# A change to a kernel

A Trainium2 kernel in raw Bass. Each change is traced through the code before it is run; then its result is given, and at the end why.

## The inputs

The reference program's inputs, by name, type and shape:

~~~text
x: float32 [1, 512, 512]
ctx_1024: float32 [1, 8192, 512]
L0_xattn_Wq: float32 [512, 512]
L0_xattn_bq: float32 [512]
L0_xattn_Wk: float32 [512, 512]
L0_xattn_bk: float32 [512]
L0_xattn_Wv: float32 [512, 512]
L0_xattn_bv: float32 [512]
L0_xattn_Wo: float32 [512, 512]
L0_xattn_bo: float32 [512]
L0_attn_W_qkv: float32 [512, 1536]
L0_attn_qn_w: float32 [512]
L0_attn_kn_w: float32 [512]
L0_attn_W_out: float32 [512, 512]
L0_attn_b_out: float32 [512]
L0_ffn_Wr: float32 [512, 8]
L0_ffn_router_bias: float32 [8]
L0_ffn_Wg: float32 [4, 512, 256]
L0_ffn_Wu: float32 [4, 512, 256]
L0_ffn_Wd: float32 [4, 256, 512]
L0_ffn_conv_w: float32 [4, 1, 512]
L0_ffn_conv_b: float32 [512]
~~~

## The kernel

This version passes the check below. Parts that the changes do not touch are left out, as marked.

~~~python
from contextlib import ExitStack
import concourse.bass as bass
from concourse import mybir
ALU = mybir.AluOpType
ACT = mybir.ActivationFunctionType
AX = mybir.AxisListType
F32 = mybir.dt.float32
F32R = mybir.dt.float32r
P = 128
D = 512
C = D // P
T = 512
TT = T // P
KEYS = 8192
KB = 512
NB = KEYS // KB
KC = KB // P
STEPS = NB * TT
GROUP = 2 * TT
GROUPS = STEPS // GROUP
HALF = T // 2
# ... lines 22 to 29 left out
E = 8
EM = 4
HID = 256
# ... lines 33 to 39 stand in the diff
PIECE = C * HID
PIECES = [("g", 0), ("u", 0), ("g", 1), ("u", 1), ("d", 0), ("g", 2), ("u", 2), ("d", 1), ("g", 3), ("u", 3),
          ("d", 2), ("d", 3)]
COLS = {}
NCOLS = 0
for _name, _n in (("bq", C), ("bk", C), ("bv", C), ("qn", C), ("conv_b", C), ("conv_w", C * TAPS), ("wr", C * E)):
    COLS[_name] = NCOLS
# ... lines 47 to 49 left out
def perceiver_block(nc, x, ctx_t, ctx_n, wq_t, wk_in, wv_t, wo_t, wqkv_in, wout_in, pieces, cols_in, rows_in, out):
    with ExitStack() as stack:
        def sb(name, shape, dt=F32, on=stack):
            return on.enter_context(nc.sbuf_tensor(name, shape, dt))
        def sem(name):
            return stack.enter_context(nc.semaphore(name))
        bank = stack.enter_context(nc.psum_tensor("bank", [P, 8, 512], F32))
        ident = sb("ident", [P, P])
        cols = sb("cols", [P, NCOLS])
        rows = sb("rows", [P, NROWS])
        xs = sb("xs", [P, TT, D])
        xn = sb("xn", [P, TT, D])
        stats = sb("stats", [P, TT, 6])
        mv = sb("mv", [P, TT, 2])
# ... lines 64 to 69 stand in the diff
        def col(name, i):
            a = COLS[name] + i
            return cols[:, a:a + 1]
# ... lines 73 to 75 left out
        def at(kib, name, shape, dt=F32):
            size = 4
            for n in shape[1:]:
                size *= n
            assert kib * 1024 + size <= ARENA * 1024
            return nc.alloc_sbuf_tensor_at(name, shape, dt, offset=base + int(kib * 1024))
        def parts(kib, name, shape):
            size = 4
            for n in shape[1:]:
                size *= n
            return at(kib, name + "_h", shape, F32R), at(kib + size / 1024, name + "_l", shape, F32R)
        xT = parts(0, "xT", [P, C, T])
        wq = parts(16, "wq", [P, C, D])
        wk = parts(32, "wk", [P, C, D])
# ... lines 90 to 97 stand in the diff
        wo = parts(32, "wo", [P, C, D])
        qk = parts(48, "qk", [P, C, T])
        raw_t = [at(64 + 8 * b, f"raw_t{b}", [P, C, KB]) for b in range(2)]
        raw_n = [at(80 + 8 * b, f"raw_n{b}", [P, KC, D]) for b in range(2)]
        ct = [parts(96 + 16 * b, f"ct{b}", [P, C, KB]) for b in range(2)]
        cn = [parts(128 + 16 * b, f"cn{b}", [P, KC, D]) for b in range(2)]
        probs = [at(160 + 2 * b, f"probs{b}", [P, KB]) for b in range(2)]
        pt = [parts(164 + 4 * b, f"pt{b}", [P, KC, P]) for b in range(2)]
        acc = xn
        small = at(175.5, "small", [P, 11 * TT])
# ... lines 108 to 110 left out
        block_max, neg_max, exp_bias, key_bias, alpha, row_sum, den, inv_den = (stat(n) for n in range(2, 10))
        kvmask = at(172.5, "kvmask", [P, VW])
        lower = at(173.25, "lower", [P, E, E])
        wr = parts(175.6875, "wr", [P, C, E])
        wqkv = [ct[0], cn[0], ct[1]]
        wout = cn[1]
        vT = parts(48, "vT", [P, C, T])
        square = at(48, "square", [P, D])
        qs = at(64, "qs", [P, TT, D])
        ks = at(72, "ks", [P, TT, D])
        vs = at(80, "vs", [P, TT, C, VW])
        qrT = at(160, "qrT", [P, C, T])
        kv = at(168.25, "kv", [P, C, VW])
        heads = qs
        late = at(62, "late", [P, 512])
# ... lines 126 to 138 left out
        sig = late_stat(160, TT, E)
# ... lines 140 to 146 left out
        piece_raw = [at(176 + 4 * b, f"piece_raw{b}", [P, PIECE]) for b in range(2)]
        piece = [parts(k, f"piece{n}", [P, PIECE]) for n, k in enumerate((16, 24, 32, 40, 96, 104, 112, 120, 128, 136, 144, 152))]
        order = {(kind, e): n for n, (kind, e) in enumerate(PIECES)}
        xf = at(160, "xf", [P, C, PAD + T])
        score_rows = at(168.25, "score_rows", [E, T])
        above = at(170.25, "above", [P, TT, E, E])
        tied = at(171.25, "tied", [P, TT, E, E])
        conv = at(48, "conv", [P, C, T])
        relu_x = at(56, "relu_x", [P, 2, D])
        hid = [parts(64 + 4 * b, f"hid{b}", [P, T]) for b in range(3)]
        hid_full = [at(76 + 2 * b, f"hid_full{b}", [P, T]) for b in range(2)]
        act_g = [at(80 + 2 * b, f"act_g{b}", [P, T]) for b in range(2)]
        x_loaded = [sem(f"x_loaded{t}") for t in range(TT)]
        cols_loaded = sem("cols_loaded")
# ... lines 161 to 169 left out
        wq_ready = sem("wq_ready")
        wk_high = sem("wk_high")
        wk_ready = sem("wk_ready")
        wvo_high = sem("wvo_high")
        wvo_ready = sem("wvo_ready")
# ... lines 175 to 180 stand in the diff
        ln_step = sem("ln_step")
        var_ready = sem("var_ready")
        std_ready = sem("std_ready")
# ... lines 184 to 186 left out
        xh_ready = sem("xh_ready")
        xl_ready = sem("xl_ready")
        xf_ready = sem("xf_ready")
# ... lines 190 to 197 stand in the diff
        qk_psum = sem("qk_psum")
        qkh_ready = sem("qkh_ready")
        qkl_ready = sem("qkl_ready")
        keyb_psum = sem("keyb_psum")
        init_done = sem("init_done")
# ... lines 203 to 235 left out
        qrT_ready = sem("qrT_ready")
        kv_psum = sem("kv_psum")
        kv_ready = sem("kv_ready")
# ... lines 239 to 246 left out
        route_step = sem("route_step")
        scoreT_psum = sem("scoreT_psum")
        cw_ready = sem("cw_ready")
# ... lines 250 to 262 left out
        def wait(eng, s, n):
            if isinstance(n, int) and n <= 0:
                return
            eng.wait_ge(s, n)
        def over_steps(eng, step):
# ... lines 268 to 272 left out
            for u in range(GROUP):
                step(STEPS - GROUP + u, u, last=True)
        block = stack.enter_context(nc.Block())
        @block.sync
        def _(sp):
# ... lines 278 to 282 left out
            sp.dma_start(cols[:], cols_in).then_inc(cols_loaded, 16)
            sp.dma_start(wk_raw[:], wk_in).then_inc(wk_loaded, 16)
            for b in range(2):
                sp.dma_start(raw_t[b][:], ctx_t[b]).then_inc(raw_loaded[b], 16)
                sp.dma_start(raw_n[b][:], ctx_n[b]).then_inc(raw_loaded[b], 16)
# ... lines 288 to 293 left out
            with sp.Fori(1, NB // 2) as g:
                for b in range(2):
                    sp.wait_ge(ctxl_ready, g * (2 * TT) + (b - 1) * TT)
                    sp.dma_start(raw_t[b][:], ctx_t[bass.ds(g * 2 + b, 1)].rearrange("a p c k -> (a p) c k")).then_inc(raw_loaded[b], 16)
                    sp.dma_start(raw_n[b][:], ctx_n[bass.ds(g * 2 + b, 1)].rearrange("a p c k -> (a p) c k")).then_inc(raw_loaded[b], 16)
            for b in range(2):
                sp.wait_ge(ctxl_ready, (NB - 1 + b) * TT)
                sp.dma_start(raw_t[b][:], wqkv_in[2 * b]).then_inc(raw_loaded[b], 16)
                sp.dma_start(raw_n[b][:], wqkv_in[1] if b == 0 else wout_in).then_inc(raw_loaded[b], 16)
# ... lines 303 to 310 left out
        def _(pool):
            pool.memset(ident[:], 0.0).then_inc(ident_ready, 1)
            pool.wait_ge(ident_ready, 1)
            pool.affine_select(out=ident[:], in_=ident[:], compare_op=ALU.not_equal, fill=1.0, base=0,
                               pattern=[[-1, P]], channel_multiplier=1).then_inc(ident_ready, 1)
            for e in range(C):
                pool.wait_ge(wq_high, e + 1)
# ... lines 318 to 327 stand in the diff
            pool.tensor_tensor(wr[1][:].rearrange("p c e -> p (c e)"), cols[:, a:a + C * E],
                               wr[0][:].rearrange("p c e -> p (c e)").bitcast(F32), ALU.subtract).then_inc(wr_ready, 1)
            pool.wait_ge(xnT_psum, TT)
# ... lines 331 to 333 left out
            for t in range(TT):
                pool.tensor_tensor(xs[:, t, :], xs[:, t, :], row("bo"), ALU.add).then_inc(bo_added, 1)
            pool.wait_ge(qk_psum, 2 * C)
            for n, (raw, w, loaded) in enumerate(((wv_raw, wv, wv_loaded), (wo_raw, wo, wo_loaded))):
# ... lines 338 to 340 left out
                pool.tensor_tensor(w[1][:], raw[:], w[0][:].bitcast(F32), ALU.subtract).then_inc(wvo_ready, 1)
# ... lines 342 to 358 left out
            def split_piece(n):
# ... lines 360 to 362 left out
                pool.tensor_tensor(piece[n][1][:], piece_raw[n % 2][:], piece[n][0][:].bitcast(F32),
                                   ALU.subtract).then_inc(piece_ready, 1)
# ... lines 365 to 368 left out
            for t in range(TT):
                pool.tensor_tensor(xs[:, t, :], xs[:, t, :], row("b_out"), ALU.add).then_inc(bout_added, 1)
# ... lines 371 to 382 left out
        XT_BANKS = (0, 1, 2, 3)
        Q_BANKS = ((4, 5, 6, 7), (0, 1, 2, 3))
# ... lines 385 to 387 left out
        X1_BANKS = (6, 7, 0, 1)
        KQV_BANKS = (2, 3, 4, 5, 6, 7)
        QT_BANKS = (0, 1)
        KV_BANKS = (2, 3, 4, 5)
        LA_BANKS = (6, 0, 2, 4)
        HEAD_BANKS = (6, 7, 0, 1)
        X2_BANKS = (4, 5, 6, 7)
        MASKS = 2 + 2 * HG + E - 1
        @block.scalar
        def _(act):
            def std_of(n):
                t = n % TT
                act.wait_ge(var_ready, n + 1)
                act.activation(std[:, t:t + 1], var[:, t:t + 1], ACT.Sqrt).then_inc(std_ready, 1)
            def high_xT(n, banks):
                t = n % TT
                act.wait_ge(xnT_psum, n + 1)
                act.copy(xT[0][:, :, t * P:(t + 1) * P],
                         bank[:, banks[t], :].rearrange("p (c t) -> p c t", c=C)).then_inc(xh_ready, 1)
            def apply_of(n):
                t = n % TT
                act.wait_ge(shift_ready, n + 1)
                act.activation(xn[:, t, :], xs[:, t, :], ACT.Identity, bias=shift[:, t:t + 1],
                               scale=rstd[:, t:t + 1]).then_inc(xn_ready, 1)
# ... lines 412 to 443 stand in the diff
                act.copy(qk[0][:, c, h:h + HALF], bank[:, Q_BANKS[n // C][c], h:h + HALF]).then_inc(qkh_ready, 1)
            def step(i, u, last=False):
                if not (isinstance(i, int) and i == 0):
# ... lines 447 to 449 left out
                    act.copy(pt[b][0][:], bank[:, 2 + b, :].rearrange("p (c k) -> p c k", c=KC)).then_inc(pth_ready, 1)
                if isinstance(i, int) and i >= STEPS:
# ... lines 452 to 458 left out
                next_high(i, t, 1 - m)
            def next_high(i, t, nb):
                if t == 0:
                    act.wait_ge(raw_loaded[nb], (i + TT - nb * TT) * 4 + 32)
                if t < 2:
                    wait(act, s_done, i - t)
                    act.copy(ct[nb][0][:, 2 * t:2 * t + 2, :], raw_t[nb][:, 2 * t:2 * t + 2, :]).then_inc(ctxh_ready, 1)
                else:
                    v = 2 * (t - 2)
                    wait(act, pv_done, i - t)
                    act.copy(cn[nb][0][:, v:v + 2, :], raw_n[nb][:, v:v + 2, :]).then_inc(ctxh_ready, 1)
            over_steps(act, step)
            step(STEPS, 0, last=True)
            act.wait_ge(wvo_ready, 2)
            high_xT(TT + 0, ON_BANKS)
            high_xT(TT + 1, ON_BANKS)
            next_high(STEPS, 0, 1)
            high_xT(TT + 2, ON_BANKS)
            high_xT(TT + 3, ON_BANKS)
            next_high(STEPS + 1, 1, 1)
            for n in range(2 * C):
                c, h = n % C, n // C * HALF
# ... lines 481 to 493 stand in the diff
                act.activation(rms[:, t, s:s + 1], rms[:, t, s:s + 1], ACT.Sqrt).then_inc(rms_ready, 1)
            def square_of(t, s, done):
                act.wait_ge(done, t + 1)
# ... lines 497 to 500 left out
            def queries(t):
                act.wait_ge(qsT_psum, t + 1)
                for c in range(C):
                    ins = act.activation(qrT[:, c, t * P:(t + 1) * P], bank[:, QT_BANKS[t % 2], c * P:(c + 1) * P],
                                         ACT.Relu, scale=col("qn", c))
                ins.then_inc(qrT_ready, 1)
            for t in range(TT):
# ... lines 508 to 513 left out
                act.copy(vs[:, t, :, 0:P],
                         bank[:, KQV_BANKS[(3 * t + 2) % 6], :].rearrange("p (c k) -> p c k", c=C)).then_inc(v_ready, 1)
                if t < 2:
                    high_xT(2 * TT + t + 2, X1_BANKS)
# ... lines 518 to 541 stand in the diff
                wait(act, down_psum, (m - 2) * TT)
                act.copy(hid[m % 3][0][:], hid_full[m % 2][:]).then_inc(hidh_ready, 1)
            act.wait_ge(route_psum, 2)
            act.activation(score_rows[:], bank[0:E, 4, :], ACT.Sigmoid).then_inc(sig_ready, 1)
            for m in range(M):
# ... lines 547 to 551 left out
                if 2 <= m < 2 + TT:
                    t = m - 2
                    act.wait_ge(cw_ready, 1)
# ... lines 555 to 558 left out
        def _(dve):
            lnc = [0]
            def ln_chain(ins):
                ins.then_inc(ln_step, 1)
                lnc[0] += 1
                dve.wait_ge(ln_step, lnc[0])
            def ln_stats(n):
# ... lines 566 to 568 left out
                dve.tensor_scalar(var[:, t:t + 1], mv[:, t, 1:2], LN_EPS, None, ALU.add).then_inc(var_ready, 1)
            def ln_scale(n):
# ... lines 571 to 573 left out
                dve.tensor_scalar(shift[:, t:t + 1], mv[:, t, 0:1], rstd[:, t:t + 1], -1.0, ALU.mult,
                                  ALU.mult).then_inc(shift_ready, 1)
            def low_xT(n, banks):
                t = n % TT
                dve.wait_ge(xh_ready, n + 1)
# ... lines 579 to 591 stand in the diff
                v = 2 * (t % 2)
# ... lines 593 to 621 stand in the diff
                    t, b = (u - 3) % TT, (u - 3) % 2
                    dve.wait_ge(pv_done, i - 2)
                    dve.wait_ge(alpha_ready, i - 2)
                    wait(dve, den_done, i - 3)
                    dve.scalar_tensor_tensor(out=acc[:, t, :], in0=acc[:, t, :], scalar=alpha[:, t:t + 1],
                                             in1=bank[:, 4 + b, :], op0=ALU.mult, op1=ALU.add).then_inc(acc_done, 1)
                    dve.scalar_tensor_tensor(out=den[:, t:t + 1], in0=den[:, t:t + 1], scalar=alpha[:, t:t + 1],
                                             in1=row_sum[:, t:t + 1], op0=ALU.mult, op1=ALU.add).then_inc(den_done, 1)
                    if last and i - 3 >= STEPS - TT:
                        dve.wait_ge(den_done, i - 2)
                        dve.reciprocal(inv_den[:, t:t + 1], den[:, t:t + 1]).then_inc(inv_ready, 1)
                        dve.wait_ge(inv_ready, t + 1)
# ... lines 634 to 640 stand in the diff
                    dve.reduce_max(block_max[:, t:t + 1], bank[:, b, :], AX.X).then_inc(max_step, 1)
                    dve.wait_ge(max_step, i * 2 + 1)
                    dve.tensor_scalar(run_max[:, 1 - m, t:t + 1], block_max[:, t:t + 1], key_bias[:, t:t + 1],
                                      run_max[:, m, t:t + 1], ALU.add, ALU.max).then_inc(max_step, 1)
                    dve.wait_ge(max_step, i * 2 + 2)
# ... lines 646 to 651 stand in the diff
                    dve.tensor_tensor(pt[b][1][:], bank[:, 2 + b, :].rearrange("p (c k) -> p c k", c=KC),
                                      pt[b][0][:].bitcast(F32), ALU.subtract).then_inc(ptl_ready, 1)
            over_steps(dve, step)
            step(STEPS, 0, last=True)
            low_xT(TT + 0, ON_BANKS)
            split_low(TT - 1, 0, STEPS + TT - 1)
            step(STEPS + 1, 1, last=True)
            low_xT(TT + 1, ON_BANKS)
            step(STEPS + 2, 2, last=True)
            low_xT(TT + 2, ON_BANKS)
            split_low(0, 1, STEPS + TT)
            low_xT(TT + 3, ON_BANKS)
            for n in range(2 * C):
                c, h = n % C, n // C * HALF
                dve.wait_ge(vTh_ready, n + 1)
# ... lines 667 to 676 stand in the diff
                dve.tensor_tensor(xs[:, t, :], xs[:, t, :], bank[:, Y_BANKS[t], :], ALU.add).then_inc(x1_ready, 1)
                dve.wait_ge(x1_ready, t + 1)
                ln_stats(TT + t)
                ln_scale(TT + t)
                if t >= 2:
                    low_xT(2 * TT + t - 2, X1_BANKS)
            def over_rms(t, s):
                n = 2 * t + s
                dve.wait_ge(q_ssq, n + 1)
                dve.tensor_scalar(rms[:, t, s:s + 1], ssq[:, t, s:s + 1], 1.0 / D, RMS_EPS, ALU.mult,
                                  ALU.add).then_inc(ms_ready, 1)
                dve.wait_ge(rms_ready, n + 1)
                dve.reciprocal(rrms[:, t, s:s + 1], rms[:, t, s:s + 1]).then_inc(rrms_ready, 1)
            for t in range(TT):
                over_rms(t, 0)
                dve.wait_ge(rrms_ready, 2 * t + 1)
                dve.scalar_tensor_tensor(out=ks[:, t, :], in0=bank[:, KQV_BANKS[3 * t % 6], :], scalar=rrms[:, t, 0:1],
                                         in1=row("kn"), op0=ALU.mult, op1=ALU.mult).then_inc(kw_ready, 1)
# ... lines 695 to 697 left out
                if t < 2:
                    low_xT(2 * TT + t + 2, X1_BANKS)
            dve.wait_ge(masks_ready, MASKS)
            for c in range(C):
                dve.wait_ge(kv_psum, c + 1)
                dve.tensor_tensor(kv[:, c, :], bank[:, KV_BANKS[c], 0:VW], kvmask[:], ALU.mult).then_inc(kv_ready, 1)
            for t in range(TT):
                dve.wait_ge(la_psum, t + 1)
                la = bank[:, LA_BANKS[t]:LA_BANKS[t] + 2, 0:2 * VW].rearrange("p b (g w) -> p b g w", g=2)
                dve.tensor_scalar(norm[:, t].rearrange("p (b g) h -> p b g h", b=2), la[:, :, :, P:VW], DEN_EPS, None,
                                  ALU.add).then_inc(norm_ready, 1)
# ... lines 709 to 711 left out
                for b in range(2):
                    ins = dve.tensor_tensor(
                        heads[:, t, b * 2 * P:(b + 1) * 2 * P].rearrange("p (g h e) -> p g h e", g=2, h=HG),
                        la[:, b, :, 0:P].rearrange("p g (h e) -> p g h e", h=HG),
                        rnorm[:, t, 2 * b:2 * b + 2, :].unsqueeze(3).to_broadcast([P, 2, HG, DH]), ALU.mult)
# ... lines 717 to 723 stand in the diff
                dve.tensor_tensor(xs[:, t, :], xs[:, t, :], bank[:, HEAD_BANKS[t], :], ALU.add).then_inc(x2_ready, 1)
# ... lines 725 to 730 stand in the diff
            low_xT(4 * TT + 2, X2_BANKS)
            low_xT(4 * TT + 3, X2_BANKS)
            rc = [0]
            def route(ins):
                ins.then_inc(route_step, 1)
                rc[0] += 1
                dve.wait_ge(route_step, rc[0])
# ... lines 738 to 744 stand in the diff
                    others = biased[:, t, :].unsqueeze(1).to_broadcast([P, E, E])
                    dve.tensor_tensor(above[:, t], others, mine, ALU.is_gt)
                    ins = dve.tensor_tensor(tied[:, t], others, mine, ALU.is_equal)
                route(ins)
                route(dve.tensor_tensor(tied[:], tied[:], lower[:].unsqueeze(1).to_broadcast([P, TT, E, E]), ALU.mult))
                route(dve.tensor_tensor(above[:], above[:], tied[:], ALU.add))
                route(dve.reduce_sum(rank[:], above[:], AX.X))
                route(dve.scalar_tensor_tensor(out=gate[:], in0=rank[:], scalar=1.5, in1=sig[:], op0=ALU.is_lt, op1=ALU.mult))
                route(dve.reduce_sum(gsum[:], gate[:], AX.X))
                route(dve.tensor_scalar(gsum[:], gsum[:], TOP_EPS, None, ALU.add))
                route(dve.reciprocal(grec[:], gsum[:]))
                dve.tensor_tensor(cw[:], gate[:], grec[:].unsqueeze(2).to_broadcast([P, TT, E]), ALU.mult).then_inc(cw_ready, 1)
                dve.wait_ge(cw_ready, 1)
                route(dve.tensor_tensor(cw_id[:], cw[:, :, 4], cw[:, :, 6], ALU.add))
            def experts(m):
# ... lines 760 to 762 left out
                dve.tensor_tensor(hid_full[m % 2][:], act_g[m % 2][:], bank[:, 2 + m % 2, :], ALU.mult).then_inc(hid_full_ready, 1)
            def low_hid(m):
                dve.wait_ge(hidh_ready, m + 1)
                dve.tensor_tensor(hid[m % 3][1][:], hid_full[m % 2][:], hid[m % 3][0][:].bitcast(F32),
                                  ALU.subtract).then_inc(hid_ready, 1)
            terms = [0]
            last_term = [0] * TT
            def add_term(t, in0, scalar):
                wait(dve, xs_added, last_term[t])
                if scalar is None:
                    ins = dve.tensor_tensor(xs[:, t, :], xs[:, t, :], in0, ALU.add)
                else:
                    ins = dve.scalar_tensor_tensor(out=xs[:, t, :], in0=in0, scalar=scalar, in1=xs[:, t, :],
                                                   op0=ALU.mult, op1=ALU.add)
                ins.then_inc(xs_added, 1)
# ... lines 778 to 784 left out
            def conv_chain(ins):
                ins.then_inc(conv_step, 1)
# ... lines 787 to 790 left out
            for m in range(M):
# ... lines 792 to 803 left out
                if 2 <= m < 2 + C:
                    c = m - 2
                    def tap(j):
                        return cols[:, COLS["conv_w"] + c * TAPS + j:COLS["conv_w"] + c * TAPS + j + 1]
                    conv_chain(dve.tensor_scalar(conv[:, c, :], xf[:, c, 0:T], tap(0), col("conv_b", c), ALU.mult, ALU.add))
                    for j in range(1, TAPS):
                        ins = dve.scalar_tensor_tensor(out=conv[:, c, :], in0=xf[:, c, j:j + T], scalar=tap(j),
                                                       in1=conv[:, c, :], op0=ALU.mult, op1=ALU.add)
                        if j < TAPS - 1:
                            conv_chain(ins)
                    ins.then_inc(conv_ready, 1)
# ... lines 815 to 819 left out
            for t in range(TT):
                dve.wait_ge(down_psum, (M - 1) * TT + t + 1)
                wait(dve, xs_added, last_term[t])
                dve.scalar_tensor_tensor(out=xs[:, t, :], in0=bank[:, 4 + t, :], scalar=cw[:, t, EM - 1:EM],
                                         in1=xs[:, t, :], op0=ALU.mult, op1=ALU.add).then_inc(out_ready, 1)
        @block.tensor
        def _(pe):
            def transpose_tile(src, t, dst):
                for c in range(C):
                    ins = pe.transpose(bank[:, dst, c * P:(c + 1) * P], src[:, t, c * P:(c + 1) * P], ident[:])
                return ins
            def project(dst, lhs, rhs, starts=True, stops=True, cols=slice(0, 512), rows=slice(0, P)):
                n = len(lhs)
                for c in range(n):
                    (a_h, a_l), (b_h, b_l) = lhs[c], rhs[c]
                    for k, (a, b) in enumerate(((a_h, b_h), (a_h, b_l), (a_l, b_h))):
                        ins = pe.matmul(bank[rows, dst, cols], a, b, start=(starts and c == 0 and k == 0),
                                        stop=(stops and c == n - 1 and k == 2))
                return ins
            def cut(w, c, a, b):
                return w[0][:, c, a:b], w[1][:, c, a:b]
            pe.wait_ge(ident_ready, 2)
            for n in range(WARM):
                pe.matmul(bank[:, 7, 0:P], ident[:], ident[:], start=True, stop=True)
            def transpose_x(t):
                pe.wait_ge(xn_ready, t + 1)
                transpose_tile(xn, t, XT_BANKS[t]).then_inc(xnT_psum, 1)
            def q_half(h, e):
                pe.wait_ge(xl_ready, 2 * (h + 1))
                pe.wait_ge(wq_ready, e + 1)
                part = slice(h * HALF, (h + 1) * HALF)
                project(Q_BANKS[h][e], [cut(wq, e, c * P, (c + 1) * P) for c in range(C)],
                        [cut(xT, c, part.start, part.stop) for c in range(C)], cols=part).then_inc(q_psum, 1)
# ... lines 853 to 862 left out
            pe.wait_ge(wk_ready, 1)
            for h in range(2):
                pe.wait_ge(qTl_ready, (h + 1) * C)
                part = slice(h * HALF, (h + 1) * HALF)
# ... lines 867 to 884 stand in the diff
                wait(pe, ptl_ready, i - 1)
                for c in range(KC):
                    ins = pe.transpose(bank[:, 2 + b, c * P:(c + 1) * P], probs[b][:, c * P:(c + 1) * P], ident[:])
                ins.then_inc(t_done, 1)
            def weighted_sums(i, u):
# ... lines 890 to 894 left out
                ins = project(4 + b, [cut(pt[b], c, 0, P) for c in range(KC)],
                              [cut(cn[m], c, 0, D) for c in range(KC)])
                ins.then_inc(pv_done, 1)
            def step(i, u, last=False):
                if not (isinstance(i, int) and i >= STEPS):
                    scores(i, u)
                if not (isinstance(i, int) and (i < 1 or i > STEPS)):
                    transposes(i - 1, (u - 1) % GROUP)
                if not (isinstance(i, int) and i < 2):
# ... lines 904 to 908 left out
            def v_half(h, e):
                pe.wait_ge(xl_ready, TT + 2 * (h + 1))
                part = slice(h * HALF, (h + 1) * HALF)
                project(V_BANKS[h][e], [cut(wv, c, e * P, (e + 1) * P) for c in range(C)],
                        [cut(xT, c, part.start, part.stop) for c in range(C)], cols=part).then_inc(v_psum, 1)
            transposes(STEPS - 1, GROUP - 1)
            transpose_output(0)
            weighted_sums(STEPS - 2, GROUP - 2)
            transpose_output(1)
            weighted_sums(STEPS - 1, GROUP - 1)
            transpose_output(2)
            pe.wait_ge(ptl_ready, STEPS)
# ... lines 921 to 923 left out
            pe.wait_ge(acc_done, STEPS)
# ... lines 925 to 928 left out
            def transpose_x1(t):
                pe.wait_ge(xn_ready, 2 * TT + t + 1)
                transpose_tile(xn, t, X1_BANKS[t]).then_inc(xnT_psum, 1)
            for t in range(TT):
# ... lines 933 to 935 left out
                project(Y_BANKS[t], [cut(vT, e, t * P, (t + 1) * P) for e in range(C)],
                        [cut(wo, e, 0, D) for e in range(C)]).then_inc(y_psum, 1)
            transpose_x1(1)
            def transpose_q(t):
                pe.wait_ge(qs_ready, t + 1)
                wait(pe, qrT_ready, t - 1)
                for c in range(C):
                    ins = pe.transpose(bank[:, QT_BANKS[t % 2], c * P:(c + 1) * P], qs[:, t, c * P:(c + 1) * P], ident[:])
                ins.then_inc(qsT_psum, 1)
            pe.wait_ge(ctxl_ready, (NB + 2) * TT)
            for t in range(TT):
                pe.wait_ge(xl_ready, 2 * TT + t + 1)
                for s, (w, done) in enumerate(((wqkv[1], k2_psum), (wqkv[0], q2_psum), (wqkv[2], v2_psum))):
# ... lines 949 to 955 left out
                    project(KQV_BANKS[n % 6], [cut(xT, c, t * P, (t + 1) * P) for c in range(C)],
                            [cut(w, c, 0, D) for c in range(C)]).then_inc(done, 1)
# ... lines 958 to 969 left out
            pe.wait_ge(pads_ready, 1)
            for c in range(C):
                for t in range(TT):
# ... lines 973 to 985 stand in the diff
            def transpose_x2(t):
# ... lines 987 to 998 stand in the diff
                    transpose_heads(t + 2)
            def route_half(h):
                pe.wait_ge(xf_ready, 1)
                pe.wait_ge(xl_ready, 4 * TT + 2 * (h + 1))
                pe.wait_ge(wr_ready, 1)
                part = slice(h * HALF, (h + 1) * HALF)
                project(4, [cut(wr, c, 0, E) for c in range(C)], [cut(xT, c, part.start, part.stop) for c in range(C)],
                        cols=part, rows=slice(0, E)).then_inc(route_psum, 1)
            def expert(kind, e, chunks):
                return [w[:].rearrange("p (c n) -> p c n", c=chunks) for w in piece[order[kind, e]]]
            def up(m, part=slice(0, T)):
                e, i = m // IC, m % IC
                pe.wait_ge(xl_ready, 4 * TT + part.stop // P)
                x_parts = [cut(xT, c, part.start, part.stop) for c in range(C)]
                pe.wait_ge(piece_ready, order["g", e] + 1)
                wait(pe, silu_ready, m - 1)
                gates = project(m % 2, [cut(expert("g", e, C), c, i * P, (i + 1) * P) for c in range(C)], x_parts, cols=part)
                if part.stop == T:
# ... lines 1017 to 1019 left out
                values = project(2 + m % 2, [cut(expert("u", e, C), c, i * P, (i + 1) * P) for c in range(C)], x_parts, cols=part)
                if part.stop == T:
                    values.then_inc(u_psum, 1)
            def down(m):
                e, i = m // IC, m % IC
                pe.wait_ge(piece_ready, order["d", e] + 1)
# ... lines 1026 to 1032 stand in the diff
                    project(4 + t, [tuple(h[:, t * P:(t + 1) * P] for h in hid[m % 3])],
# ... lines 1034 to 1039 stand in the diff
            transpose_x2(3)
            up(1, first)
            route_half(1)
# ... lines 1043 to 1045 left out
            for t in range(TT):
                ins = pe.transpose(bank[:, 5, t * E:(t + 1) * E], score_rows[:, t * P:(t + 1) * P], ident[0:E, 0:E])
            ins.then_inc(scoreT_psum, 1)
# ... lines 1049 to 1055 left out
            for t in range(TT):
                for c in range(C):
                    ins = pe.transpose(bank[:, t, c * P:(c + 1) * P], conv[:, c, t * P:(t + 1) * P], ident[:])
                ins.then_inc(conv_psum, 1)
            down(M - 2)
            down(M - 1)
def kernel(x, ctx_1024, L0_xattn_Wq, L0_xattn_bq, L0_xattn_Wk, L0_xattn_bk, L0_xattn_Wv, L0_xattn_bv, L0_xattn_Wo,
# ... lines 1063 to 1070 left out
    def column(v):
        return np.asarray(v).reshape(-1, P).T
# ... lines 1073 to 1075 left out
    arrays = {
# ... lines 1077 to 1081 left out
        "wv_t": on_partitions(np.asarray(L0_xattn_Wv).T),
        "wo_t": on_partitions(np.asarray(L0_xattn_Wo).T),
# ... lines 1084 to 1100 left out
    return result.results[0]["out"].reshape(1, T, D)
~~~

## The check

Each version is built for the chip and then run in the instruction-level simulator with its race detector on. The run must end, and the outputs must be finite and agree with the reference within bounds. A version can fail by a data race, a semaphore race, a deadlock, NaN or inf, wrong values, a read of memory that it has not written, or a refusal by the build. The simulator fills memory that was never written with NaN and refuses most reads of bytes that still belong to an earlier tile.

## Change 1, to the kernel above

~~~diff
--- before.py
+++ after.py
@@ -33,7 +33,7 @@
 IC = HID // P
 M = EM * IC
 TAPS = 4
-WARM = 40
+WARM = 16
 PAD = TAPS - 1
 LOWEST = -3.0e38
 ARENA = 184
@@ -64,6 +64,7 @@
         var = sb("var", [P, TT])
         std = sb("std", [P, TT])
         rstd = sb("rstd", [P, TT])
+        ones = sb("ones", [P, 1])
         shift = sb("shift", [P, TT])
         arena = sb("arena", [P, ARENA * 256])
         base = nc.sbuf_base - ARENA * 1024
@@ -90,8 +91,7 @@
         wq_raw = at(144, "wq_raw", [P, C, D])
         wk_raw = at(152, "wk_raw", [P, C, D])
         qT = parts(144, "qT", [P, C, T])
-        bk = parts(164, "bk", [P, C, P])
-        diagonal = at(168, "diagonal", [P, TT, P])
+        qb = at(164, "qb", [P, C, T])
         wv_raw = at(0, "wv_raw", [P, C, D])
         wo_raw = at(8, "wo_raw", [P, C, D])
         wv = parts(16, "wv", [P, C, D])
@@ -175,6 +175,7 @@
         raw_loaded = [sem(f"raw_loaded{b}") for b in range(2)]
         out_stored = sem("out_stored")
         ident_ready = sem("ident_ready")
+        ones_ready = sem("ones_ready")
         pads_ready = sem("pads_ready")
         masks_ready = sem("masks_ready")
         bo_added = sem("bo_added")
@@ -190,8 +191,7 @@
         q_psum = sem("q_psum")
         qTh_ready = sem("qTh_ready")
         qTl_ready = sem("qTl_ready")
-        bk_high = sem("bk_high")
-        bk_ready = sem("bk_ready")
+        qb_step = sem("qb_step")
         acc_cleared = sem("acc_cleared")
         wr_high = sem("wr_high")
         wr_ready = sem("wr_ready")
@@ -318,10 +318,8 @@
                 pool.tensor_tensor(wq[1][:, e, :], wq_raw[:, e, :], wq[0][:, e, :].bitcast(F32), ALU.subtract).then_inc(wq_ready, 1)
             pool.wait_ge(wk_high, 1)
             pool.tensor_tensor(wk[1][:], wk_raw[:], wk[0][:].bitcast(F32), ALU.subtract).then_inc(wk_ready, 1)
-            pool.wait_ge(bk_high, 1)
-            a = COLS["bk"]
-            pool.tensor_tensor(bk[1][:], cols[:, a:a + C].unsqueeze(2).to_broadcast([P, C, P]), bk[0][:].bitcast(F32),
-                               ALU.subtract).then_inc(bk_ready, 1)
+            pool.memset(ones[:], 1.0).then_inc(ones_ready, 1)
+            pool.wait_ge(cols_loaded, 16)
             a = COLS["wr"]
             pool.tensor_copy(wr[0][:].rearrange("p c e -> p (c e)"), cols[:, a:a + C * E]).then_inc(wr_high, 1)
             pool.wait_ge(wr_high, 1)
@@ -412,32 +410,42 @@
             def high_wq(e):
                 act.wait_ge(wq_loaded[e], 16)
                 act.copy(wq[0][:, e, :], wq_raw[:, e, :]).then_inc(wq_high, 1)
-            for t in range(TT):
-                std_of(t)
-                apply_of(t)
-                if t >= 1:
-                    high_xT(t - 1, XT_BANKS)
-                    high_wq(t - 1)
-            high_xT(TT - 1, XT_BANKS)
-            high_wq(TT - 1)
+            std_of(0)
+            apply_of(0)
+            std_of(1)
+            apply_of(1)
+            high_xT(0, XT_BANKS)
+            high_wq(0)
+            high_xT(1, XT_BANKS)
+            std_of(2)
+            apply_of(2)
+            high_wq(1)
+            std_of(3)
+            apply_of(3)
+            high_xT(2, XT_BANKS)
+            high_wq(2)
+            high_xT(3, XT_BANKS)
+            high_wq(3)
             act.wait_ge(wk_loaded, 16)
             act.copy(wk[0][:], wk_raw[:]).then_inc(wk_high, 1)
-            act.wait_ge(cols_loaded, 16)
-            a = COLS["bk"]
-            act.copy(bk[0][:], cols[:, a:a + C].unsqueeze(2).to_broadcast([P, C, P])).then_inc(bk_high, 1)
-            act.wait_ge(raw_loaded[0], 32)
-            for u in range(TT):
+            def high_block(u):
                 src, dst = (raw_t[0], ct[0][0]) if u < 2 else (raw_n[0], cn[0][0])
                 v = 2 * (u % 2)
                 act.copy(dst[:, v:v + 2, :], src[:, v:v + 2, :]).then_inc(ctxh_ready, 1)
-            act.wait_ge(cols_loaded, 16)
-            act.wait_ge(wq_ready, C)
-            act.wait_ge(wk_ready, 1)
-            for n in range(2 * C):
+            def high_q(n):
                 c, h = n % C, n // C * HALF
                 act.wait_ge(q_psum, n + 1)
                 act.activation(qT[0][:, c, h:h + HALF], bank[:, Q_BANKS[n // C][c], h:h + HALF], ACT.Identity,
                                bias=col("bq", c)).then_inc(qTh_ready, 1)
+            act.wait_ge(cols_loaded, 16)
+            act.wait_ge(wq_ready, C)
+            act.wait_ge(wk_ready, 1)
+            for n in range(C):
+                high_q(n)
+            act.wait_ge(raw_loaded[0], 32)
+            for n in range(C):
+                high_block(n)
+                high_q(C + n)
             for n in range(2 * C):
                 c, h = n % C, n // C * HALF
                 act.wait_ge(qk_psum, n + 1)
@@ -481,13 +489,13 @@
                 act.wait_ge(v_psum, n + 1)
                 act.activation(vT[0][:, c, h:h + HALF], bank[:, V_BANKS[n // C][c], h:h + HALF], ACT.Identity,
                                bias=col("bv", c)).then_inc(vTh_ready, 1)
-            next_high(STEPS + 2, 2, 1)
-            next_high(STEPS + 3, 3, 1)
-            for t in range(TT):
+                if C <= n < C + 2:
+                    next_high(STEPS + n - C + 2, n - C + 2, 1)
+            for t in range(TT):
+                if t >= 2:
+                    high_xT(2 * TT + t - 2, X1_BANKS)
                 std_of(TT + t)
                 apply_of(TT + t)
-                if t >= 2:
-                    high_xT(2 * TT + t - 2, X1_BANKS)
             act.wait_ge(ctxl_ready, (NB + 2) * TT)
             def root(t, s):
                 act.wait_ge(ms_ready, 2 * t + s + 1)
@@ -518,24 +526,28 @@
                 if t >= 1:
                     queries(t - 1)
             queries(TT - 1)
-            for t in range(TT):
+            for t in range(TT - 1):
                 high_xT(3 * TT + t, HEAD_BANKS)
             def whole_xT(t):
                 act.wait_ge(xl_ready, 4 * TT + t + 1)
                 act.copy(xf[:, :, PAD + t * P:PAD + (t + 1) * P],
                          bank[:, X2_BANKS[t], :].rearrange("p (c t) -> p c t", c=C)).then_inc(xf_ready, 1)
-            for t in range(TT):
-                if t == 2:
-                    high_xT(4 * TT + 0, X2_BANKS)
-                    high_xT(4 * TT + 1, X2_BANKS)
-                if t == 3:
-                    whole_xT(0)
-                    whole_xT(1)
-                    high_xT(4 * TT + 2, X2_BANKS)
-                std_of(2 * TT + t)
-                apply_of(2 * TT + t)
+            std_of(2 * TT)
+            high_xT(3 * TT + 3, HEAD_BANKS)
+            apply_of(2 * TT)
+            std_of(2 * TT + 1)
+            apply_of(2 * TT + 1)
+            high_xT(4 * TT, X2_BANKS)
+            std_of(2 * TT + 2)
+            apply_of(2 * TT + 2)
+            high_xT(4 * TT + 1, X2_BANKS)
+            std_of(2 * TT + 3)
+            apply_of(2 * TT + 3)
+            high_xT(4 * TT + 2, X2_BANKS)
+            whole_xT(0)
+            whole_xT(1)
+            high_xT(4 * TT + 3, X2_BANKS)
             whole_xT(2)
-            high_xT(4 * TT + 3, X2_BANKS)
             whole_xT(3)
             def high_hid(m):
                 act.wait_ge(hid_full_ready, m + 1)
@@ -579,13 +591,18 @@
                 dve.tensor_tensor(xT[1][:, :, t * P:(t + 1) * P],
                                   bank[:, banks[t], :].rearrange("p (c t) -> p c t", c=C),
                                   xT[0][:, :, t * P:(t + 1) * P].bitcast(F32), ALU.subtract).then_inc(xl_ready, 1)
-            for t in range(TT):
+            def first_norm(t):
                 dve.wait_ge(x_loaded[t], 16)
                 ln_stats(t)
                 ln_scale(t)
-                if t:
-                    low_xT(t - 1, XT_BANKS)
-            low_xT(TT - 1, XT_BANKS)
+            first_norm(0)
+            first_norm(1)
+            first_norm(2)
+            low_xT(0, XT_BANKS)
+            low_xT(1, XT_BANKS)
+            first_norm(3)
+            low_xT(2, XT_BANKS)
+            low_xT(3, XT_BANKS)
             def split_low(t, b, q):
                 dve.wait_ge(ctxh_ready, q + 1)
                 raw, split = (raw_t, ct) if t < 2 else (raw_n, cn)
@@ -593,29 +610,39 @@
                 dve.tensor_tensor(split[b][1][:, v:v + 2, :], raw[b][:, v:v + 2, :],
                                   split[b][0][:, v:v + 2, :].bitcast(F32),
                                   ALU.subtract).then_inc(ctxl_ready, 1)
-            for t in range(TT - 1):
-                split_low(t, 0, t)
             dve.wait_ge(cols_loaded, 16)
-            for n in range(2 * C):
+            def low_q(n):
                 c, h = n % C, n // C * HALF
                 dve.wait_ge(qTh_ready, n + 1)
-                dve.scalar_tensor_tensor(out=qT[1][:, c, h:h + HALF], in0=bank[:, Q_BANKS[n // C][c], h:h + HALF], scalar=col("bq", c),
-                                         in1=qT[0][:, c, h:h + HALF].bitcast(F32), op0=ALU.add,
+                dve.tensor_scalar(qb[:, c, h:h + HALF], bank[:, Q_BANKS[n // C][c], h:h + HALF], col("bq", c),
+                                  col("bk", c), ALU.add, ALU.mult).then_inc(qb_step, 1)
+                dve.scalar_tensor_tensor(out=qT[1][:, c, h:h + HALF], in0=bank[:, Q_BANKS[n // C][c], h:h + HALF],
+                                         scalar=col("bq", c), in1=qT[0][:, c, h:h + HALF].bitcast(F32), op0=ALU.add,
                                          op1=ALU.subtract).then_inc(qTl_ready, 1)
+            def low_qk(n):
+                c, h = n % C, n // C * HALF
+                dve.wait_ge(qkh_ready, n + 1)
+                dve.tensor_tensor(qk[1][:, c, h:h + HALF], bank[:, Q_BANKS[n // C][c], h:h + HALF],
+                                  qk[0][:, c, h:h + HALF].bitcast(F32), ALU.subtract).then_inc(qkl_ready, 1)
+            for n in range(C):
+                low_q(n)
+            for n in range(C):
+                if n < TT - 1:
+                    split_low(n, 0, n)
+                low_q(C + n)
             dve.memset(run_max[:, 0, :], LOWEST).then_inc(init_done, 1)
             dve.memset(den[:], 0.0).then_inc(init_done, 1)
-            for n in range(2 * C):
-                c, h = n % C, n // C * HALF
-                dve.wait_ge(qkh_ready, n + 1)
-                dve.tensor_tensor(qk[1][:, c, h:h + HALF], bank[:, Q_BANKS[n // C][c], h:h + HALF], qk[0][:, c, h:h + HALF].bitcast(F32),
-                                  ALU.subtract).then_inc(qkl_ready, 1)
+            low_qk(0)
+            dve.wait_ge(qb_step, 2 * C)
+            dve.tensor_tensor(qb[:, 0:2, :], qb[:, 0:2, :], qb[:, 2:4, :], ALU.add).then_inc(qb_step, 1)
+            low_qk(1)
+            dve.wait_ge(qb_step, 2 * C + 1)
+            dve.tensor_tensor(qb[:, 0, :], qb[:, 0, :], qb[:, 1, :], ALU.add).then_inc(qb_step, 1)
+            for n in range(2, 2 * C):
+                low_qk(n)
             dve.wait_ge(keyb_psum, 1)
-            dve.wait_ge(ident_ready, 2)
-            dve.tensor_tensor(diagonal[:], bank[:, 4, :].rearrange("p (t k) -> p t k", t=TT),
-                              ident[:].unsqueeze(1).to_broadcast([P, TT, P]), ALU.mult).then_inc(init_done, 1)
+            dve.tensor_copy(key_bias[:], bank[:, 4, 0:TT]).then_inc(init_done, 1)
             dve.wait_ge(init_done, 3)
-            dve.reduce_sum(key_bias[:], diagonal[:], AX.X).then_inc(init_done, 1)
-            dve.wait_ge(init_done, 4)
             dve.wait_ge(acc_cleared, 1)
             def step(i, u, last=False):
                 if not (isinstance(i, int) and i < 3):
@@ -634,7 +661,8 @@
                         dve.tensor_scalar(acc[:, t, :], acc[:, t, :], inv_den[:, t:t + 1], None, ALU.mult).then_inc(xn_ready, 1)
                 live = not (isinstance(i, int) and i >= STEPS)
                 t, b, m = u % TT, u % 2, (u // TT) % 2
-                if live:
+                early = isinstance(i, int) and i < 2
+                if live and not early:
                     split_low((t - 1) % TT, m if t == 0 else 1 - m, i + 3)
                 if live:
                     dve.wait_ge(s_done, i + 1)
@@ -646,6 +674,8 @@
                     dve.tensor_scalar(neg_max[:, t:t + 1], run_max[:, 1 - m, t:t + 1], -SCALE, None, ALU.mult)
                     dve.tensor_scalar(exp_bias[:, t:t + 1], run_max[:, 1 - m, t:t + 1], key_bias[:, t:t + 1], -SCALE,
                                       ALU.subtract, ALU.mult).then_inc(bias_ready, 1)
+                if early:
+                    split_low((t - 1) % TT, m if t == 0 else 1 - m, i + 3)
                 if not (isinstance(i, int) and (i == 0 or i > STEPS)):
                     b = (u - 1) % 2
                     dve.wait_ge(pth_ready, i)
@@ -667,10 +697,8 @@
                 dve.scalar_tensor_tensor(out=vT[1][:, c, h:h + HALF], in0=bank[:, V_BANKS[n // C][c], h:h + HALF],
                                          scalar=col("bv", c), in1=vT[0][:, c, h:h + HALF].bitcast(F32), op0=ALU.add,
                                          op1=ALU.subtract).then_inc(vTl_ready, 1)
-                if n == C - 1:
-                    split_low(1, 1, STEPS + TT + 1)
-            split_low(2, 1, STEPS + TT + 2)
-            split_low(3, 1, STEPS + TT + 3)
+                if C - 1 <= n < C + 2:
+                    split_low(n - C + 2, 1, STEPS + TT + n - C + 2)
             dve.wait_ge(bo_added, TT)
             for t in range(TT):
                 dve.wait_ge(y_psum, t + 1)
@@ -717,7 +745,6 @@
                 ins.then_inc(heads_ready, 1)
                 if t >= 1:
                     low_xT(3 * TT + t - 1, HEAD_BANKS)
-            low_xT(4 * TT - 1, HEAD_BANKS)
             for t in range(TT):
                 dve.wait_ge(z_psum, t + 1)
                 dve.wait_ge(bout_added, t + 1)
@@ -725,6 +752,8 @@
                 dve.wait_ge(x2_ready, t + 1)
                 ln_stats(2 * TT + t)
                 ln_scale(2 * TT + t)
+                if t == 0:
+                    low_xT(4 * TT - 1, HEAD_BANKS)
                 if t == 2:
                     low_xT(4 * TT, X2_BANKS)
                     low_xT(4 * TT + 1, X2_BANKS)
@@ -738,7 +767,8 @@
             def router():
                 dve.wait_ge(scoreT_psum, 1)
                 scores = bank[:, 5, 0:TT * E].rearrange("p (t e) -> p t e", t=TT)
-                dve.tensor_copy(sig[:], scores)
+                dve.tensor_copy(sig[:], scores).then_inc(route_step, 1)
+                rc[0] += 1
                 route(dve.tensor_tensor(biased[:], scores, row("rb").unsqueeze(1).to_broadcast([P, TT, E]), ALU.add))
                 for t in range(TT):
                     mine = biased[:, t, :].unsqueeze(2).to_broadcast([P, E, E])
@@ -867,18 +897,22 @@
                 for c in range(C):
                     project(Q_BANKS[h][c], [cut(wk, e, c * P, (c + 1) * P) for e in range(C)],
                             [cut(qT, e, part.start, part.stop) for e in range(C)], cols=part).then_inc(qk_psum, 1)
-            pe.wait_ge(bk_ready, 1)
-            pe.wait_ge(qkl_ready, C)
-            project(4, [cut(bk, e, 0, P) for e in range(C)], [cut(qT, e, 0, T) for e in range(C)]).then_inc(keyb_psum, 1)
-            pe.wait_ge(qkl_ready, 2 * C)
             def scores(i, u):
                 t, b, m = u % TT, u % 2, (u // TT) % 2
+                if isinstance(i, int) and i < 3:
+                    pe.wait_ge(qkl_ready, C + 1 + i if i < 2 else 2 * C)
                 if t == 0:
                     pe.wait_ge(ctxl_ready, i + 2)
                 wait(pe, exp_done, i - 1)
                 ins = project(b, [cut(qk, c, t * P, (t + 1) * P) for c in range(C)],
                               [cut(ct[m], c, 0, KB) for c in range(C)])
                 ins.then_inc(s_done, 1)
+                if isinstance(i, int) and i == 0:
+                    pe.wait_ge(qb_step, 2 * C + 2)
+                    pe.wait_ge(ones_ready, 1)
+                    for n in range(TT):
+                        ins = pe.matmul(bank[:, 4, n:n + 1], qb[:, 0, n * P:(n + 1) * P], ones[:], start=True, stop=True)
+                    ins.then_inc(keyb_psum, 1)
             def transposes(i, u):
                 b = u % 2
                 pe.wait_ge(exp_done, i + 1)
@@ -973,13 +1007,16 @@
                     ins = pe.matmul(bank[:, KV_BANKS[c], 0:VW], ks[:, t, c * P:(c + 1) * P], vs[:, t, c, :],
                                     start=(t == 0), stop=(t == TT - 1))
                 ins.then_inc(kv_psum, 1)
-            pe.wait_ge(kv_ready, C)
-            pe.wait_ge(qrT_ready, C)
-            for t in range(TT):
+            def linear(t):
+                pe.wait_ge(qrT_ready, TT)
                 for c in range(C):
+                    if t == 0:
+                        pe.wait_ge(kv_ready, c + 1)
                     ins = pe.matmul(bank[:, LA_BANKS[t] + c // 2, c % 2 * VW:(c % 2 + 1) * VW],
                                     qrT[:, c, t * P:(t + 1) * P], kv[:, c, :], start=True, stop=True)
                 ins.then_inc(la_psum, 1)
+            for t in range(TT - 1):
+                linear(t)
             def transpose_heads(t):
                 pe.wait_ge(heads_ready, t + 1)
                 transpose_tile(heads, t, HEAD_BANKS[t]).then_inc(xnT_psum, 1)
@@ -987,12 +1024,12 @@
                 pe.wait_ge(xn_ready, 3 * TT + t + 1)
                 transpose_tile(xn, t, X2_BANKS[t]).then_inc(xnT_psum, 1)
             transpose_heads(0)
+            linear(TT - 1)
             transpose_heads(1)
             for t in range(TT):
                 pe.wait_ge(xl_ready, 3 * TT + t + 1)
                 if t == TT - 1:
                     transpose_x2(0)
-                    transpose_x2(1)
                 project(HEAD_BANKS[t], [cut(xT, c, t * P, (t + 1) * P) for c in range(C)],
                         [cut(wout, c, 0, D) for c in range(C)]).then_inc(z_psum, 1)
                 if t < 2:
@@ -1026,7 +1063,7 @@
                 pe.wait_ge(hid_ready, m + 1)
                 if m == 0:
                     pe.wait_ge(xf_ready, TT)
-                    pe.wait_ge(cw_ready, 1)
+                    pe.wait_ge(route_step, 2)
                 for t in range(TT):
                     if e > 0 and i == 0:
                         pe.wait_ge(xs_added, terms_with(e - 1, t))
@@ -1034,6 +1071,7 @@
                                   [cut(expert("d", e, IC), i, 0, D)], starts=(i == 0),
                             stops=(i == IC - 1)).then_inc(down_psum, 1)
             first, second = slice(0, HALF), slice(HALF, T)
+            transpose_x2(1)
             transpose_x2(2)
             route_half(0)
             up(0, first)
~~~

### Trace

1. The hunks, in order.
 - `WARM` 40 to 16: warm-up matmuls, bank 7.
 - `ones` [P,1]: new tensor before the arena.
 - `bk` and `diagonal` go; `qb` [P,C,T] at 164.
 - Semaphores: `ones_ready` and `qb_step` added, `bk_high` and `bk_ready` removed.
 - Pool: the bk split goes; a memset of `ones` and a wait on `cols_loaded` come.
 - ACT: reordered first norm; `high_q` interleaved with `high_block`; V-phase `next_high` moved into the loop; `high_xT` before `std_of`; heads and X2 order changed.
 - DVE: `first_norm` order, `low_q` with `qb`, two adds, `key_bias` from bank 4, early `split_low`, V and heads order, first router increment.
 - PE: `scores` waits, keyb matmuls, `linear(t)`, later `transpose_x2(1)`, `down(0)` waiting on `route_step`.

2. Space and operands. `ones` is 4 bytes per partition, a small growth. `qb` is 4*512*4 = 8 KiB, 164 to 172 KiB, below `small` at 175.5 and `kvmask` at 172.5, but over both `pt` slots. The keyb matmul has lhsT [128,128], rhs [128,1] and an output of one fp32 column, all fp32. The `low_q` tensor_scalar has one PSUM input and two fp32 pointer scalars. Each of these is legal.

3. First norm: can the ACT and DVE orders lock? DVE runs norms 0, 1, 2. `ln_scale(2)` needs `std_of(2)`, which ACT issues after `high_xT(1)`; that needs `xnT_psum` 2, hence only applies 0 and 1. DVE then does `low_xT` 0 and 1 and norm 3. ACT's `std_of(3)` needs only `var_ready` 4, and `high_xT(2)` comes after. `high_wq(2)` still follows only `high_xT(2)`, as before, so the unseen PE interleaving gains no new need. No cycle.

4. Query phase. ACT does `high_q` 0..3, then block n and `high_q(4+n)`. DVE does `low_q` 0..3, then `split_low(n,0,n)` (ctxh n+1) and `low_q(4+n)`. The orders agree. Does PE overwrite bank 4 for qk while DVE's new tensor_scalar reads it? PE waits for `qTl_ready` 4, which the later DVE instruction raises. The Trainium skill's PSUM page describes the VectorE queue as strict FIFO, and the increment sits on a completing instruction behind that read. Ordered.

5. `qb` arithmetic. Eight increments take `qb_step` to 8, filling each chunk c and half h. DVE waits for 8, adds chunks 2,3 to 0,1 (9), waits for 9, adds chunk 1 to 0 (10). PE waits for `2*C+2` = 10. Column n of bank 4 is the sum over partitions of `qb[:,0,n*128:...]`, the query's dot product with bk, one query per partition: the shape and value that the old diagonal gave. Each `start=True` clears bits, not data, and nothing accumulates across columns, so four columns survive.

6. The first scores. `pe.wait_ge(qkl_ready, C + 1 + i ...)`: for i=0 it is 5, so `low_qk` 0..4 are complete: half 0 is split and bank 0 (n=4) is free. For i=1 it is 6, freeing bank 1. For i=2 it is 8, covering half 1. Transposes(0) write bank 2 with only 6 awaited on that semaphore; does `low_qk(6)` still read it? Transposes wait for `exp_done` 1, which needs DVE's step 0, issued after all `low_qk`. Closed. Bank 4 for keyb was last read by `low_qk(0)`, below 5.

7. Can scores(0) and DVE block each other? PE needs ctxl 2 (three splits are done) and `qb_step` 10, both issued before DVE waits for `keyb_psum`. `init_done` reaches 3: two memsets and the copy. Bank 4 is next written by weighted_sums(0), after the pt chain, which follows that copy.

8. `qb` against `pt`. ACT writes `pt[0][0]` at 164 in step 1 after the transposes, whose wait is in unprinted lines but whose data come from bank 2. PE issues transposes(0) after keyb, and matmuls complete in program order by the TensorE page of the Trainium skill. DVE's writes precede `qb_step` 10. No overlap in time.

9. Early splits. At i=0 `split_low(3,0,3)` needs ctxh 4, done by `high_block(3)`. At i=1 `split_low(0,1,4)` needs ctxh 5, from ACT's step 0. `ptl_ready` 1 comes later in DVE's queue than the split of cn[0], so PV 0 has its operand through the pt low half. At i=2 the usual place resumes with q=5. The count stays in order 3, 4, 5.

10. Pool. `ones` is set before PE's `ones_ready` wait; `cols` for `wr` gets its own `cols_loaded` 16 in place of the removed `bk_high`. DVE no longer reads `ident`, so its dropped wait costs nothing.

11. V and y. ACT at n=4,5 raises ctxh for q=STEPS+6,7; DVE splits q=STEPS+5,6,7 at n=3,4,5. The n=3 data come from `next_high(STEPS+1,1,1)` before the loop. In the LN loop at t=2 ACT's `high_xT(8)` needs `transpose_x1(0)`, fed by an apply already issued at t=0; at t=3 x1(1) needs the apply at t=1. DVE's `ln_scale` then proceeds.

12. Linear attention. c=0..3 use `kv_ready` c+1 with `kv[:, c, :]`; linear(0) writes 6,7 while DVE still reads 2..5. By linear(1) all four are ready. linear(3), banks 4,5, follows `transpose_heads(0)`, which needs only `heads_ready` 1. DVE's t=1 `low_xT(12)` needs that transpose, t=2 needs `la_psum` 3 and heads(1), and t=3 needs `la_psum` 4. No cycle. `qrT` is read later, and `xf` shares its bytes; `whole_xT` starts far behind. The xf pad writer is in unprinted lines, so its gate cannot be traced.

13. Output norm. DVE t=0: z 1, var 9, std 9, shift 9, then `low_xT(15)`, which needs ACT's `high_xT(15)` between std and apply, and heads(3) from PE trip 1. PE trip 3 needs xl 16 and xn 13: both follow. ACT's `high_xT(16)` needs x2(0) in that trip; `high_xT(17)` needs x2(1), after the loop, with xn 14 already given. DVE at t=2 waits for xh 18, and apply(10) has its shift. `route_half(0)` needs `xf_ready` 1; `whole_xT(0)` follows `high_xT(18)`, fed by x2(2), issued ahead of the route. `high_xT(19)` comes after, so no cycle.

14. Router. The sig copy gives `route_step` 1, biased gives 2; both reads of bank 5 are behind PE's wait for 2. Only DVE raises that semaphore. Banks 4, 6 and 7 are covered by the sigmoid/scoreT chain and `xf_ready` 4. `cw` is read by DVE alone in the printed lines.

15. Weighing. The riskiest new access is scores(0) and keyb in banks 0 and 4 while DVE still splits qk; `qkl_ready` 5 and `qb_step` 10 close it. What remains open is only the unprinted gates, chiefly the xf pads. The forecast is a pass.

Verdict before the run: it passes the check (chance of passing: 83 in 100).

### Result

The version passed the check.

## Why change 1 passed

A near version failed with a data race:

~~~text
PsumBankConflict: PSUM bank conflict (core 0): PE WRITE(bank) and the earlier DVE READ(bank) both use PSUM bank 7, partitions 0-31, and nothing orders them: the earlier instruction is DVE instruction #32 and engine PE is only synchronized with DVE instructions through #31.
[cut]
~~~

From that version to this one:

~~~diff
--- before.py
+++ after.py
@@ -615,4 +615,6 @@
                 c, h = n % C, n // C * HALF
                 dve.wait_ge(qTh_ready, n + 1)
+                dve.tensor_scalar(qb[:, c, h:h + HALF], bank[:, Q_BANKS[n // C][c], h:h + HALF], col("bq", c),
+                                  col("bk", c), ALU.add, ALU.mult).then_inc(qb_step, 1)
                 dve.scalar_tensor_tensor(out=qT[1][:, c, h:h + HALF], in0=bank[:, Q_BANKS[n // C][c], h:h + HALF],
                                          scalar=col("bq", c), in1=qT[0][:, c, h:h + HALF].bitcast(F32), op0=ALU.add,
@@ -623,17 +625,10 @@
                 dve.tensor_tensor(qk[1][:, c, h:h + HALF], bank[:, Q_BANKS[n // C][c], h:h + HALF],
                                   qk[0][:, c, h:h + HALF].bitcast(F32), ALU.subtract).then_inc(qkl_ready, 1)
-            def times_bk(n):
-                c, h = n % C, n // C * HALF
-                ins = dve.tensor_scalar(qb[:, c, h:h + HALF], bank[:, Q_BANKS[n // C][c], h:h + HALF], col("bq", c),
-                                        col("bk", c), ALU.add, ALU.mult)
-                ins.then_inc(qb_step, 1)
             for n in range(C):
                 low_q(n)
-                times_bk(n)
             for n in range(C):
                 if n < TT - 1:
                     split_low(n, 0, n)
                 low_q(C + n)
-                times_bk(C + n)
             dve.memset(run_max[:, 0, :], LOWEST).then_inc(init_done, 1)
             dve.memset(den[:], 0.0).then_inc(init_done, 1)
~~~

The easiest place to break was the new read of the query banks. `low_q` now reads each Q bank twice. PE waits for `pe.wait_ge(qTl_ready, (h + 1) * C)` before it projects qk into the same banks.

The version holds because the `dve.tensor_scalar(qb[:, c, h:h + HALF], ...)` stands before the `scalar_tensor_tensor` that raises `qTl_ready`. By the Trainium skill's PSUM page, the VectorE queue is strict FIFO, so the fourth increment covers both reads of banks 4 to 7, and the eighth those of banks 0 to 3.

In the near version `times_bk(n)` made that read after `low_q(n)` had already raised the semaphore. For n = 0 to 2 a later `low_q` in the half covered it. For n = 3, bank 7, nothing did: PE was released by `low_q(3)` while `times_bk(3)` could still read. The message fits: bank 7, an uncovered DVE read #32, PE synchronized through #31. Likely #31 is the `scalar_tensor_tensor` of `low_q(3)` and #32 is `times_bk(3)`. By the same code bank 3 was exposed at n = 7 (not run).

The deciding rule, that two engines must be ordered on one PSUM bank and quadrant, comes from the message and the PSUM page.

On a chip. No chip run of this version is shown, and a pass in the simulator leaves that open.

The trace in hindsight. The forecast was right. Step 4 decided it: it sets the new read before the `qTl_ready` increment. It asks about bank 4, the least exposed of its half; the same reasoning covers bank 7, where the near version broke. Step 15 ranks scores(0) and keyb as riskiest instead, and does not mention this place.

Step 3 is false in "still follows only `high_xT(2)`, as before": `high_wq(2)` also stands behind `std_of(3)` and `apply_of(3)`, in both versions. Its no-cycle finding stands.

The other counts recheck: `qb_step` 8, 9, 10; `qkl_ready` 5, 6, 8; `init_done` 3; xl 16, xn 13, xh 18. Steps 3, 8, 11 and 12 rested partly on left-out lines; the pass settles those doubts, the xf pads included, for the simulator only.

To carry over. When a change adds a second read of a PSUM bank that another engine will overwrite, check that the read is issued before the compute instruction of the same engine whose increment releases the writer, and test the last bank of each released group first.
